# Hand-synchronised fused state-space scan and quantised FFN kernel: ordering the reuse of the shared PSUM work buffer between chunks

A Trainium2 kernel in raw Bass, reviewed for correctness before it was run.

## The reference

~~~python
import numpy as np
import jax
import jax.numpy as jnp
def _softmax(x, axis=-1):
    return jax.nn.softmax(x, axis=axis)
def _gelu(x):
    return jax.nn.gelu(x, approximate=True)
def _silu(x):
    return jax.nn.silu(x)
def _sigmoid(x):
    return jax.nn.sigmoid(x)
def _layernorm(x, axis=-1, eps=1e-05):
    m = jnp.mean(x, axis=axis, keepdims=True)
    v = jnp.var(x, axis=axis, keepdims=True)
    return (x - m) / jnp.sqrt(v + eps)
def _scatter_add(tgt, idx, src, axis=0):
    return tgt.at[idx].add(src)
def _segment_sum(src, seg, n):
    return jax.ops.segment_sum(src, seg, n)
kernel_name = 'mk_seq_postln_d1_jaxref_r4_719219'
def setup_inputs(seed: int=0):
    np.random.seed(seed)
    _w = jnp.asarray
    def _L0_attn_setup():
        import jax, jax.numpy as jnp
        import numpy as np
        D_MODEL, D_STATE, DT_RANK = (256, 16, 64)
        B_SZ, T_LEN = (2, 512)
        key = jax.random.key(seed)
        k1, k2, k3, k4 = jax.random.split(key, 4)
        x = jax.random.normal(k1, (B_SZ, T_LEN, D_MODEL), dtype=jnp.float32)
        W_xproj = jax.random.normal(k2, (DT_RANK + 2 * D_STATE, D_MODEL), dtype=jnp.float32) / np.sqrt(D_MODEL)
        W_dt = 0.01 * jax.random.normal(k3, (D_MODEL, DT_RANK), dtype=jnp.float32)
        b_dt = jax.random.uniform(k4, (D_MODEL,), dtype=jnp.float32, minval=-np.log(D_STATE), maxval=np.log(D_STATE))
        A_log = jnp.log(jnp.arange(1, D_STATE + 1, dtype=jnp.float32))[None, :].repeat(D_MODEL, axis=0)
        Dp = jnp.ones((D_MODEL,), dtype=jnp.float32)
        return {'x': x, 'W_xproj': W_xproj, 'W_dt': W_dt, 'b_dt': b_dt, 'A_log': A_log, 'Dp': Dp}
    _L0_attn_in = _L0_attn_setup()
    def _L0_ffn_setup():
        import jax, jax.numpy as jnp
        import numpy as np
        DIM = 256
        HIDDEN = 768
        SCALE = 1.0 / 127.0
        def _dequant(w_int, dtype):
            return w_int.astype(dtype) * jnp.asarray(SCALE, dtype)
        key = jax.random.key(seed)
        k_x, k_g, k_u, k_d = jax.random.split(key, 4)
        x = jax.random.normal(k_x, (4, 512, DIM), dtype=jnp.float32)
        w_gate = jax.random.randint(k_g, (HIDDEN, DIM), -127, 128, dtype=jnp.int32)
        w_up = jax.random.randint(k_u, (HIDDEN, DIM), -127, 128, dtype=jnp.int32)
        w_down = jax.random.randint(k_d, (DIM, HIDDEN), -127, 128, dtype=jnp.int32)
        return {'x': x, 'w_gate': w_gate, 'w_up': w_up, 'w_down': w_down}
    _L0_ffn_in = _L0_ffn_setup()
    _d = {'L0_attn_x': _L0_attn_in['x'], 'L0_attn_W_xproj': _L0_attn_in['W_xproj'], 'L0_attn_W_dt': _L0_attn_in['W_dt'], 'L0_attn_b_dt': _L0_attn_in['b_dt'], 'L0_attn_A_log': _L0_attn_in['A_log'], 'L0_attn_Dp': _L0_attn_in['Dp'], 'L0_ffn_w_gate': _L0_ffn_in['w_gate'], 'L0_ffn_w_up': _L0_ffn_in['w_up'], 'L0_ffn_w_down': _L0_ffn_in['w_down']}
    _x0 = _d['L0_attn_x']
    _d['L0_attn_x'] = jax.random.normal(jax.random.fold_in(jax.random.key(seed), 1), (16, 1024, 256), dtype=_x0.dtype)
    del _x0
    return _d
def reference(L0_attn_x, L0_attn_W_xproj, L0_attn_W_dt, L0_attn_b_dt, L0_attn_A_log, L0_attn_Dp, L0_ffn_w_gate, L0_ffn_w_up, L0_ffn_w_down):
    def _L0_attn_ref(x, W_xproj, W_dt, b_dt, A_log, Dp):
        import jax, jax.numpy as jnp
        import numpy as np
        D_MODEL, D_STATE, DT_RANK = (256, 16, 64)
        B_SZ, T_LEN = (2, 512)
        dt_rank = W_dt.shape[1]
        d_s = A_log.shape[1]
        xz = jnp.einsum('btd,pd->btp', x, W_xproj)
        dt_raw = xz[..., :dt_rank]
        Bm = xz[..., dt_rank:dt_rank + d_s]
        Cm = xz[..., dt_rank + d_s:]
        dt = jax.nn.softplus(jnp.einsum('btr,dr->btd', dt_raw, W_dt) + b_dt)
        A = -jnp.exp(A_log)
        dA = jnp.exp(dt[..., None] * A)
        dBx = dt[..., None] * Bm[:, :, None, :] * x[..., None]
        def step(h, inp):
            dA_t, dBx_t, C_t = inp
            h = dA_t * h + dBx_t
            y = jnp.einsum('bds,bs->bd', h, C_t)
            return (h, y)
        h0 = jnp.zeros((x.shape[0], x.shape[2], d_s), dtype=x.dtype)
        _, ys = jax.lax.scan(step, h0, (dA.transpose(1, 0, 2, 3), dBx.transpose(1, 0, 2, 3), Cm.transpose(1, 0, 2)))
        out = ys.transpose(1, 0, 2)
        return out + Dp * x
    def _L0_ffn_ref(x, w_gate, w_up, w_down):
        import jax, jax.numpy as jnp
        import numpy as np
        DIM = 256
        HIDDEN = 768
        SCALE = 1.0 / 127.0
        def _dequant(w_int, dtype):
            return w_int.astype(dtype) * jnp.asarray(SCALE, dtype)
        wg = _dequant(w_gate, x.dtype)
        wu = _dequant(w_up, x.dtype)
        wd = _dequant(w_down, x.dtype)
        gate = jnp.einsum('bsd,hd->bsh', x, wg)
        up = jnp.einsum('bsd,hd->bsh', x, wu)
        h = jax.nn.silu(gate) * up
        return jnp.einsum('bsh,dh->bsd', h, wd)
    x = L0_attn_x
    x = _layernorm(x + _L0_attn_ref(x, L0_attn_W_xproj, L0_attn_W_dt, L0_attn_b_dt, L0_attn_A_log, L0_attn_Dp), axis=-1)
    x = _layernorm(x + _L0_ffn_ref(x, L0_ffn_w_gate, L0_ffn_w_up, L0_ffn_w_down), axis=-1)
    return x
_drawn_inputs = setup_inputs
def setup_inputs(seed=0):
    import zlib
    import numpy as np
    out = dict(_drawn_inputs(seed))
    spreads = {'L0_attn_Dp': (1.0, 0.2)}
    factors = {}
    for name, (base, spread) in spreads.items():
        noise = np.random.default_rng([zlib.crc32(name.encode()), seed]).standard_normal(out[name].shape)
        drawn = base * np.exp(spread * noise) if base else spread * noise
        out[name] = jnp.asarray(drawn.astype(out[name].dtype))
    for name, factor in factors.items():
        out[name] = (out[name] * factor).astype(out[name].dtype)
    return out
~~~

## The kernel before

This version failed with a data race:

~~~text
PsumBankConflict: PSUM bank conflict (core 0): PE WRITE(p_m) and the earlier DVE READ(p_m) both use PSUM bank 6, partitions 0-31, and nothing orders them: the earlier instruction is DVE instruction #8 and engine PE is only synchronized with DVE instructions through #7. Two engines may not access one 2048-byte PSUM bank within the same 32-partition quadrant at the same time, reads included and whether or not their bytes overlap (here partitions 0-127 on DVE and 0-127 on PE): the bank is one single-ported RAM per partition and the hardware does not arbitrate. On trn2 the NEFF runs to completion and NRT reports TRAINIUM_NC_ERROR_TYPE_PSUM_COLLISION (NRT_EXEC_COMPLETED_WITH_ERR, code 1004), a colliding read can return corrupted data and a colliding Activation or DVE write is mostly dropped; measured for every pairing of a PE write, an Activation read or write and a DVE read or write in one block, clean across quadrants and across banks. Order the two with a semaphore wait, or put them on different banks. (neuron-cc's scheduler fences such pairs, in a pass concourse does not run; Tile serializes the accesses to each PSUM bank.)
[cut]
~~~

~~~python
from contextlib import ExitStack
import concourse.bass as bass
from concourse import mybir
P = 128
F32 = mybir.dt.float32
BF16 = mybir.dt.bfloat16
F16 = mybir.dt.float16
I32 = mybir.dt.int32
ALU = mybir.AluOpType
ACT = mybir.ActivationFunctionType
T = 512
EPS = 1e-5
QUANT = 127.0
X1_SCALE = 2.0 ** 11
H_SCALE = 2.0 ** -1
POOL_STATES = (0, 2, 4, 6, 8, 10, 12, 14)
B_AHEAD = 2
Y_LAG = 2
def mamba_ffn_block(nc, x, w_xproj, w_dt, b_dt, a_log, d_skip, w_gate, w_up, w_down, out):
    BATCH, SEQ, D = x.shape
    N = a_log.shape[1]
    R = w_dt.shape[1]
    HID = w_gate.shape[0]
    DH = D // P
    NH = HID // P
    TT = T // P
    CHUNKS = BATCH * SEQ // T
    BC = 2 * N
    assert DH == 2 and SEQ == 2 * T and CHUNKS >= 4 and N == 16 and NH == 6 and R == 64 and BC == 32
    NP = len(POOL_STATES)
    ND = N - NP
    assert NP % 2 == 0
    x_chunks = x.rearrange("b (h k p) d -> (b h) p k d", p=P, k=TT)
    out_chunks = out.rearrange("b (h k p) d -> (b h) p k d", p=P, k=TT)
    with ExitStack() as ctx:
        def sb(name, shape, dt):
            return ctx.enter_context(nc.sbuf_tensor(name, shape, dt))
        def ps(name, shape):
            return ctx.enter_context(nc.psum_tensor(name, shape, F32))
        def sem(name):
            return ctx.enter_context(nc.semaphore(name))
        ident = sb("ident", [P, P], F32)
        selector = sb("selector", [3 * BC, BC, P], BF16)
        neg_a = sb("neg_a", [P, DH, N], F32)
        a_raw = sb("a_raw", [P, DH, N], F32)
        skip_raw = sb("skip_raw", [P, DH], F32)
        skip1 = sb("skip1", [P, DH], F32)
        skip_diag = sb("skip_diag", [P, DH, P], F32)
        w_xproj_rows = sb("w_xproj_rows", [R + BC, D], F32)
        w_dt_rows = sb("w_dt_rows", [P, DH, R], F32)
        wt_rank = sb("wt_rank", [P, DH, R], F32)
        wt_bc = sb("wt_bc", [P, DH, 3 * BC], F32)
        wt_dt = sb("wt_dt", [R + 1, DH, P], F32)
        w_int = sb("w_int", [P, 3, NH * D], I32)
        w_float = sb("w_float", [P, 3, NH * D], F32)
        wt_gate = sb("wt_gate", [P, DH, HID], F16)
        wt_up = sb("wt_up", [P, DH, HID], F16)
        wt_down = sb("wt_down", [P, NH, D], F16)
        eps_tile = sb("eps_tile", [P, TT], F32)
        neg_half = sb("neg_half", [P, TT], F32)
        neg_one = sb("neg_one", [P, TT], F32)
        x_in = sb("x_in", [P, TT, D], F32)
        x_t = sb("x_t", [P, 2, DH, T], F32)
        rank_t = sb("rank_t", [R + 1, T], F32)
        bc_parts = sb("bc_parts", [3 * BC, 2, T], BF16)
        bc_rest = sb("bc_rest", [3 * BC, T], F32)
        bc_mid = sb("bc_mid", [BC, T], BF16)
        sp_abs = sb("sp_abs", [P, DH, T], F32)
        sp_exp = sb("sp_exp", [P, DH, T], F32)
        sp_log = sb("sp_log", [P, DH, T], F32)
        dt = sb("dt", [P, 2, DH, T], F32)
        u = sb("u", [P, 2, DH, T], F32)
        b_bc = sb("b_bc", [P, 2, T], F32)
        c_bc = sb("c_bc", [P, 2, T], F32)
        ub = sb("ub", [P, 4, DH, T], F32)
        h = sb("h", [P, 4, DH, T], F32)
        h_carry = sb("h_carry", [P, N, DH], F32)
        z = sb("z", [P, DH, T], F32)
        x1 = sb("x1", [P, TT, D], F32)
        x1_t = sb("x1_t", [P, 2, DH, T], F16)
        tanh_g = sb("tanh_g", [P, T], F32)
        silu_g = sb("silu_g", [P, T], F32)
        hid = sb("hid", [P, 2, T], F32)
        hid16 = sb("hid16", [P, 2, NH, T], F16)
        res = sb("res", [P, TT, D], F32)
        res_n = sb("res_n", [P, TT, D], F32)
        stats = sb("stats", [P, 2, TT, 6], F32)
        mean_var = sb("mean_var", [P, 2, TT, 2], F32)
        var_eps = sb("var_eps", [P, 2, TT], F32)
        rstd = sb("rstd", [P, 2, TT], F32)
        neg_mean = sb("neg_mean", [P, 2, TT], F32)
        shift = sb("shift", [P, 2, TT], F32)
        p_da = ps("p_da", [P, DH, T])
        p_y = ps("p_y", [P, DH, T])
        p_b = ps("p_b", [P, T])
        p_c = ps("p_c", [P, T])
        p_m = ps("p_m", [P, 2, T])
        p_m_flat = p_m[:, :, :].rearrange("p a t -> p (a t)")
        p_m_tok = p_m[:, :, :].rearrange("p a (k d) -> p (a k) d", d=D)
        s_small_in = sem("s_small_in")
        s_w_in = sem("s_w_in")
        s_x_in = sem("s_x_in")
        s_out = sem("s_out")
        s_fill = sem("s_fill")
        s_const = sem("s_const")
        s_ones = sem("s_ones")
        s_wfloat = sem("s_wfloat")
        s_wt_ps = sem("s_wt_ps")
        s_wt = sem("s_wt")
        s_a_exp = sem("s_a_exp")
        s_neg_a = sem("s_neg_a")
        s_skip1 = sem("s_skip1")
        s_skip_diag = sem("s_skip_diag")
        s_xt_ps = sem("s_xt_ps")
        s_xt = sem("s_xt")
        s_proj_ps = sem("s_proj_ps")
        s_part1 = sem("s_part1")
        s_rank = sem("s_rank")
        s_rest = sem("s_rest")
        s_part2 = sem("s_part2")
        s_parts = sem("s_parts")
        s_dt_ps = sem("s_dt_ps")
        s_sp_abs = sem("s_sp_abs")
        s_sp_exp = sem("s_sp_exp")
        s_sp_log = sem("s_sp_log")
        s_dt = sem("s_dt")
        s_u = sem("s_u")
        s_b_ps = sem("s_b_ps")
        s_b = sem("s_b")
        s_ub = sem("s_ub")
        s_da = sem("s_da")
        s_scan = sem("s_scan")
        s_carry = sem("s_carry")
        s_c_ps = sem("s_c_ps")
        s_c = sem("s_c")
        s_hc_dve = sem("s_hc_dve")
        s_hc_pool = sem("s_hc_pool")
        s_y = sem("s_y")
        s_z = sem("s_z")
        s_zt_ps = sem("s_zt_ps")
        s_stats = sem("s_stats")
        s_mean = sem("s_mean")
        s_ln_a = sem("s_ln_a")
        s_ln_b = sem("s_ln_b")
        s_ln = sem("s_ln")
        s_x1 = sem("s_x1")
        s_x1t_ps = sem("s_x1t_ps")
        s_x1_hi = sem("s_x1_hi")
        s_x1_lo = sem("s_x1_lo")
        s_gu_ps = sem("s_gu_ps")
        s_tanh = sem("s_tanh")
        s_silu = sem("s_silu")
        s_hid = sem("s_hid")
        s_hid_hi = sem("s_hid_hi")
        s_hid_lo = sem("s_hid_lo")
        s_o_ps = sem("s_o_ps")
        s_res = sem("s_res")
        s_out_ready = sem("s_out_ready")
        block = ctx.enter_context(nc.Block())
        def wait(eng, s, value):
            if not isinstance(value, int) or value > 0:
                eng.wait_ge(s, value)
        def units(c, s):
            return N * c + (s + 1)
        def wait_hc(eng, c, s):
            if s in POOL_STATES:
                wait(eng, s_hc_pool, NP * c + (POOL_STATES.index(s) + 1))
            else:
                wait(eng, s_hc_dve, ND * c + (sum(q not in POOL_STATES for q in range(s)) + 1))
        def wait_c_read(eng, c, s):
            if s in POOL_STATES:
                wait(eng, s_c, NP * c + (POOL_STATES.index(s) + 1))
            else:
                wait_hc(eng, c, s)
        def unit_at(c, s, k, par):
            if s + k < 0:
                return c - 1, s + k + N, 1 - par
            if s + k >= N:
                return c + 1, s + k - N, 1 - par
            return c, s + k, par
        def over_chunks(eng, step):
            step(0, 0, 0, False, True, True)
            with eng.Fori(0, CHUNKS // 2 - 1) as i:
                step(2 * i + 1, 1, i, True, True, True)
                step(2 * i + 2, 0, i + 1, True, True, True)
            step(CHUNKS - 1, 1, CHUNKS // 2 - 1, True, True, False)
            step(CHUNKS, 0, CHUNKS // 2, True, False, False)
        SMALL_LOADS = 6
        @block.sync
        def _(sp):
            sp.dma_start(x_in[:, :, :], x_chunks[0]).then_inc(s_x_in, 16)
            sp.dma_start(w_xproj_rows[:, :], w_xproj).then_inc(s_small_in, 16)
            sp.dma_start(w_dt_rows[:, :, :], w_dt.rearrange("(h p) r -> p h r", p=P)).then_inc(s_small_in, 16)
            sp.dma_start(wt_dt[R:R + 1, :, :],
                         b_dt.rearrange("(a h p) -> a h p", a=1, p=P)).then_inc(s_small_in, 16)
            sp.dma_start(a_raw[:, :, :], a_log.rearrange("(h p) n -> p h n", p=P)).then_inc(s_small_in, 16)
            for q in range(DH):
                sp.dma_start(skip_raw[:, q:q + 1],
                             d_skip[q * P:(q + 1) * P].rearrange("(p a) -> p a", a=1)).then_inc(s_small_in, 16)
            sp.dma_start(w_int[:, 0, :].rearrange("p (j d) -> p j d", d=D),
                         w_gate.rearrange("(j p) d -> p j d", p=P)).then_inc(s_w_in, 16)
            sp.dma_start(w_int[:, 1, :].rearrange("p (j d) -> p j d", d=D),
                         w_up.rearrange("(j p) d -> p j d", p=P)).then_inc(s_w_in, 16)
            sp.dma_start(w_int[:, 2, :].rearrange("p (q f) -> p q f", q=DH),
                         w_down.rearrange("(q p) f -> p q f", p=P)).then_inc(s_w_in, 16)
            wait(sp, s_xt_ps, 1)
            sp.dma_start(x_in[:, :, :], x_chunks[1]).then_inc(s_x_in, 16)
            def store(c):
                wait(sp, s_out_ready, c + 1)
                sp.dma_start(out_chunks[bass.ds(c, 1)].rearrange("a p k d -> (a p) k d"),
                             res_n[:, :, :]).then_inc(s_out, 16)
            def load(c):
                wait(sp, s_xt_ps, c)
                sp.dma_start(x_in[:, :, :],
                             x_chunks[bass.ds(c, 1)].rearrange("a p k d -> (a p) k d")).then_inc(s_x_in, 16)
            with sp.Fori(0, CHUNKS - 2) as i:
                load(i + 2)
                store(i)
            store(CHUNKS - 2)
            store(CHUNKS - 1)
            sp.wait_ge(s_out, 16 * CHUNKS)
        @block.gpsimd
        def _(pool):
            nc.gpsimd.memset(ident[:, :], 0.0).then_inc(s_fill, 1)
            nc.gpsimd.memset(selector[:, :, :], 0.0).then_inc(s_fill, 1)
            nc.gpsimd.memset(eps_tile[:, :], EPS)
            nc.gpsimd.memset(neg_half[:, :], -0.5)
            nc.gpsimd.memset(neg_one[:, :], -1.0)
            pool.wait_ge(s_fill, 2)
            nc.gpsimd.affine_select(out=ident[:, :], in_=ident[:, :], compare_op=ALU.not_equal, fill=1.0,
                                    base=0, pattern=[[-1, P]], channel_multiplier=1).then_inc(s_const, 1)
            for part in range(3):
                pool.wait_ge(s_const, part + 1)
                nc.gpsimd.affine_select(out=selector[:, :, :], in_=selector[:, :, :], compare_op=ALU.not_equal,
                                        fill=1.0, base=-BC * part, pattern=[[-1, BC], [0, P]],
                                        channel_multiplier=1).then_inc(s_const, 1)
            def third_part(c, par):
                wait(pool, s_part2, 2 * (c + 1))
                nc.gpsimd.tensor_tensor(bc_parts[0:BC, par, :], bc_rest[0:BC, :], bc_mid[:, :],
                                        ALU.subtract).then_inc(s_parts, 1)
            def u_of(c, par):
                wait(pool, s_dt, c + 1)
                nc.gpsimd.tensor_tensor(u[:, par, :, :], dt[:, par, :, :], x_t[:, par, :, :],
                                        ALU.mult).then_inc(s_u, 1)
            def times_b(c, s, par):
                wait(pool, s_u, c + 1)
                wait(pool, s_b, units(c, s))
                wait(pool, s_scan, 2 * units(c, s) - 2 * 4)
                nc.gpsimd.tensor_tensor(ub[:, s % 4, :, :], u[:, par, :, :],
                                        b_bc[:, s % 2:s % 2 + 1, :].broadcast_to([P, DH, T]),
                                        ALU.mult).then_inc(s_ub, 1)
            def times_c(c, s, par, batch):
                i = POOL_STATES.index(s)
                wait(pool, s_c, NP * c + (i + 1))
                wait(pool, s_scan, 2 * units(c, s))
                if par == 0:
                    wait(pool, s_carry, units(batch, s))
                nc.gpsimd.tensor_tensor(h[:, s % 4, :, :], h[:, s % 4, :, :],
                                        c_bc[:, i % 2:i % 2 + 1, :].broadcast_to([P, DH, T]),
                                        ALU.mult).then_inc(s_hc_pool, 1)
            def norm_scalars(k, done, count):
                wait(pool, s_mean, count)
                nc.gpsimd.tensor_tensor(var_eps[:, k, :], mean_var[:, k, :, 1], eps_tile[:, :],
                                        ALU.add).then_inc(s_ln_a, 1)
                nc.gpsimd.tensor_tensor(neg_mean[:, k, :], mean_var[:, k, :, 0], neg_one[:, :],
                                        ALU.mult).then_inc(s_ln_a, 1)
                wait(pool, s_ln_a, 2 * count)
                nc.gpsimd.tensor_tensor(rstd[:, k, :], var_eps[:, k, :], neg_half[:, :],
                                        ALU.pow).then_inc(s_ln_b, 1)
                wait(pool, s_ln_b, count)
                nc.gpsimd.tensor_tensor(shift[:, k, :], neg_mean[:, k, :], rstd[:, k, :],
                                        ALU.mult).then_inc(s_ln, 1)
            def low_half(c, j):
                wait(pool, s_hid_hi, NH * c + (j + 1))
                nc.gpsimd.tensor_tensor(hid16[:, 1, j, :], hid[:, j % 2, :], hid16[:, 0, j, :],
                                        ALU.subtract).then_inc(s_hid_lo, 1)
            third_part(0, 0)
            u_of(0, 0)
            for s in range(B_AHEAD):
                times_b(0, s, 0)
            def step(c, par, batch, prev, core, nxt):
                for s in range(N):
                    if core:
                        ca, sa, pa = unit_at(c, s, B_AHEAD, par)
                        if sa >= B_AHEAD or nxt:
                            times_b(ca, sa, pa)
                    if prev and s == 3:
                        norm_scalars(0, s_ln, 2 * (c - 1) + 1)
                    if prev and s == 15:
                        norm_scalars(1, s_ln, 2 * (c - 1) + 2)
                    if nxt and s == 3:
                        third_part(c + 1, 1 - par)
                    if nxt and s == 6:
                        u_of(c + 1, 1 - par)
                    if prev and 8 <= s < 8 + NH:
                        low_half(c - 1, s - 8)
                    cb, sb_, pb = unit_at(c, s, -1, par)
                    if (core and s > 0 or prev and s == 0) and sb_ in POOL_STATES:
                        times_c(cb, sb_, pb, batch if s > 0 else batch - (1 - par))
            over_chunks(pool, step)
        @block.scalar
        def _(act):
            act.wait_ge(s_small_in, 16 * SMALL_LOADS)
            nc.scalar.activation(neg_a[:, :, :], a_raw[:, :, :], ACT.Exp).then_inc(s_a_exp, 1)
            act.wait_ge(s_wt_ps, 1)
            nc.scalar.copy(wt_rank[:, :, :], p_m[:, 0, 0:DH * (R + BC)].rearrange(
                "p (q r) -> p q r", q=DH)[:, :, 0:R]).then_inc(s_wt, 1)
            for part in range(3):
                nc.scalar.copy(wt_bc[:, :, part * BC:(part + 1) * BC],
                               p_m[:, 0, 0:DH * (R + BC)].rearrange(
                                   "p (q r) -> p q r", q=DH)[:, :, R:R + BC]).then_inc(s_wt, 1)
            nc.scalar.copy(wt_dt[0:R, :, :], p_m[0:R, 1, 0:DH * P].rearrange(
                "p (q r) -> p q r", q=DH)).then_inc(s_wt, 1)
            act.wait_ge(s_neg_a, 1)
            act.wait_ge(s_skip1, 1)
            act.wait_ge(s_const, 1)
            for q in range(DH):
                nc.scalar.mul(skip_diag[:, q, :], ident[:, :], skip1[:, q:q + 1]).then_inc(s_skip_diag, 1)
            dsts = ([wt_gate[:, q, :] for q in range(DH)] + [wt_up[:, q, :] for q in range(DH)]
                    + [wt_down[:, 3 * q:3 * q + 3, :].rearrange("p j d -> p (j d)") for q in range(2)])
            for n, dst in enumerate(dsts):
                act.wait_ge(s_wt_ps, n + 2)
                nc.scalar.copy(dst, p_m_flat[:, 0:HID]).then_inc(s_wt, 1)
            def x_out(c, par):
                wait(act, s_xt_ps, c + 1)
                nc.scalar.copy(x_t[:, par, :, :], p_m[:, :, :]).then_inc(s_xt, 1)
            def proj_out(c, par):
                wait(act, s_proj_ps, c + 1)
                nc.scalar.copy(rank_t[0:R, :], p_m[0:R, 1, :]).then_inc(s_rank, 1)
                nc.scalar.copy(bc_parts[:, par, :], p_m[0:3 * BC, 0, :]).then_inc(s_part1, 1)
            def second_parts(c, par):
                wait(act, s_rest, c + 1)
                nc.scalar.copy(bc_parts[BC:2 * BC, par, :], bc_rest[BC:2 * BC, :]).then_inc(s_part2, 1)
                nc.scalar.copy(bc_mid[:, :], bc_rest[0:BC, :]).then_inc(s_part2, 1)
            def softplus(c):
                wait(act, s_dt_ps, c + 1)
                nc.scalar.activation(sp_abs[:, :, :], p_m[:, :, :], ACT.Abs).then_inc(s_sp_abs, 1)
                wait(act, s_sp_abs, c + 1)
                nc.scalar.activation(sp_exp[:, :, :], sp_abs[:, :, :], ACT.Exp, scale=-1.0).then_inc(s_sp_exp, 1)
                wait(act, s_sp_exp, c + 1)
                nc.scalar.activation(sp_log[:, :, :], sp_exp[:, :, :], ACT.Ln, bias=1.0).then_inc(s_sp_log, 1)
            def b_out(c, s):
                wait(act, s_b_ps, units(c, s))
                wait(act, s_ub, units(c, s) - 2)
                nc.scalar.copy(b_bc[:, s % 2, :], p_b[:, :]).then_inc(s_b, 1)
            def c_out(c, s):
                i = POOL_STATES.index(s)
                wait(act, s_c_ps, units(c, s))
                wait(act, s_hc_pool, NP * c + (i + 1) - 2)
                nc.scalar.copy(c_bc[:, i % 2, :], p_c[:, :]).then_inc(s_c, 1)
            def decay(c, s, par, q):
                wait(act, s_dt, c + 1)
                wait(act, s_scan, 2 * units(c, s) - 2 + q - 1)
                nc.scalar.activation(p_da[:, q, :], dt[:, par, q, :], ACT.Exp,
                                     scale=neg_a[:, q, s:s + 1]).then_inc(s_da, 1)
            def z_out(c):
                wait(act, s_y, N * (c + 1))
                nc.scalar.copy(z[:, :, :], p_y[:, :, :]).then_inc(s_z, 1)
            def norm1(c):
                wait(act, s_zt_ps, c + 1)
                wait(act, s_ln, 2 * c + 1)
                for k in range(TT):
                    nc.scalar.activation(x1[:, k, :], p_m_tok[:, k, :], ACT.Identity, bias=shift[:, 0, k:k + 1],
                                         scale=rstd[:, 0, k:k + 1]).then_inc(s_x1, 1)
            def x1_high(c):
                wait(act, s_x1t_ps, c + 1)
                nc.scalar.mul(x1_t[:, 0, :, :], p_m[:, :, :], X1_SCALE).then_inc(s_x1_hi, 1)
            def tanh_of(c, j):
                wait(act, s_gu_ps, NH * c + (j + 1))
                nc.scalar.activation(tanh_g[:, :], p_m[:, 0, :], ACT.Tanh,
                                     scale=0.5 / (QUANT * X1_SCALE)).then_inc(s_tanh, 1)
            def high_half(c, j):
                wait(act, s_hid, NH * c + (j + 1))
                nc.scalar.copy(hid16[:, 0, j, :], hid[:, j % 2, :]).then_inc(s_hid_hi, 1)
            def norm2(c):
                wait(act, s_ln, 2 * c + 2)
                wait(act, s_res, 2 * (c + 1))
                wait(act, s_out, 16 * c)
                for k in range(TT):
                    ins = nc.scalar.activation(res_n[:, k, :], res[:, k, :], ACT.Identity,
                                               bias=shift[:, 1, k:k + 1], scale=rstd[:, 1, k:k + 1])
                ins.then_inc(s_out_ready, 1)
            x_out(0, 0)
            proj_out(0, 0)
            second_parts(0, 0)
            softplus(0)
            for s in range(B_AHEAD):
                b_out(0, s)
            for q in range(DH):
                decay(0, 0, 0, q)
            def step(c, par, batch, prev, core, nxt):
                for s in range(N):
                    cb, sb_, _ = unit_at(c, s, -1, par)
                    if (core and s > 0 or prev and s == 0) and sb_ in POOL_STATES:
                        c_out(cb, sb_)
                    if core:
                        ca, sa, _ = unit_at(c, s, B_AHEAD, par)
                        if sa >= B_AHEAD or nxt:
                            b_out(ca, sa)
                        ce, se, pe_ = unit_at(c, s, 1, par)
                        if se > 0 or nxt:
                            for q in range(DH):
                                decay(ce, se, pe_, q)
                    if nxt and s == 0:
                        x_out(c + 1, 1 - par)
                    if prev and s == 1:
                        z_out(c - 1)
                    if nxt and s == 1:
                        proj_out(c + 1, 1 - par)
                    if nxt and s == 2:
                        second_parts(c + 1, 1 - par)
                    if prev and s == 3:
                        norm1(c - 1)
                    if prev and s == 4:
                        x1_high(c - 1)
                    if nxt and s == 5:
                        softplus(c + 1)
                    if prev and 7 <= s < 7 + NH:
                        high_half(c - 1, s - 7)
                    if prev and 6 <= s < 6 + NH:
                        tanh_of(c - 1, s - 6)
                    if prev and s == 15:
                        norm2(c - 1)
            over_chunks(act, step)
        @block.vector
        def _(dve):
            nc.vector.memset(rank_t[R:R + 1, :], 1.0).then_inc(s_ones, 1)
            dve.wait_ge(s_a_exp, 1)
            nc.vector.tensor_scalar_mul(neg_a[:, :, :], neg_a[:, :, :], -1.0).then_inc(s_neg_a, 1)
            nc.vector.tensor_scalar_add(skip1[:, :], skip_raw[:, :], 1.0).then_inc(s_skip1, 1)
            dve.wait_ge(s_w_in, 16 * 3)
            for n in range(3):
                nc.vector.tensor_copy(w_float[:, n, :], w_int[:, n, :]).then_inc(s_wfloat, 1)
            def rest(c, par):
                wait(dve, s_proj_ps, c + 1)
                wait(dve, s_part1, c + 1)
                nc.vector.tensor_tensor(bc_rest[:, :], p_m[0:3 * BC, 0, :], bc_parts[:, par, :],
                                        ALU.subtract).then_inc(s_rest, 1)
            def dt_of(c, par):
                wait(dve, s_sp_log, c + 1)
                nc.vector.scalar_tensor_tensor(dt[:, par, :, :], p_m[:, :, :], 0.0, sp_log[:, :, :],
                                               ALU.max, ALU.add).then_inc(s_dt, 1)
            def scan(c, s, par, batch, q):
                wait(dve, s_da, 2 * units(c, s) - 1 + q)
                if q == 0:
                    wait(dve, s_ub, units(c, s))
                    wait(dve, s_y, units(c, s) - 4)
                if par == 0:
                    initial = 0.0
                else:
                    initial = h_carry[:, s, q:q + 1]
                    if q == 0:
                        wait(dve, s_carry, units(batch, s))
                nc.vector.tensor_tensor_scan(h[:, s % 4, q, :], p_da[:, q, :], ub[:, s % 4, q, :], initial,
                                             ALU.mult, ALU.add).then_inc(s_scan, 1)
            def carry(c, s):
                wait(dve, s_scan, 2 * units(c, s))
                nc.vector.tensor_copy(h_carry[:, s, :], h[:, s % 4, :, T - 1]).then_inc(s_carry, 1)
            def times_c(c, s):
                wait(dve, s_c_ps, units(c, s))
                wait(dve, s_scan, 2 * units(c, s))
                nc.vector.tensor_tensor(h[:, s % 4, :, :], h[:, s % 4, :, :],
                                        p_c[:, :].rearrange("p (a t) -> p a t", a=1).broadcast_to([P, DH, T]),
                                        ALU.mult).then_inc(s_hc_dve, 1)
            def norm_stats(k, src):
                for t in range(TT):
                    nc.vector.bn_stats(stats[:, k, t, :], src[:, t, :]).then_inc(s_stats, 1)
            def norm_mean(k):
                for t in range(TT):
                    ins = nc.vector.bn_aggr(mean_var[:, k, t, :], stats[:, k, t, :])
                ins.then_inc(s_mean, 1)
            def x1_low(c):
                wait(dve, s_x1_hi, c + 1)
                nc.vector.scalar_tensor_tensor(x1_t[:, 1, :, :], p_m[:, :, :], X1_SCALE, x1_t[:, 0, :, :],
                                               ALU.mult, ALU.subtract).then_inc(s_x1_lo, 1)
            def silu_of(c, j):
                wait(dve, s_tanh, NH * c + (j + 1))
                nc.vector.scalar_tensor_tensor(silu_g[:, :], tanh_g[:, :], 1.0, p_m[:, 0, :],
                                               ALU.add, ALU.mult).then_inc(s_silu, 1)
            def hidden(c, j):
                wait(dve, s_silu, NH * c + (j + 1))
                if j >= 2:
                    wait(dve, s_hid_lo, NH * c + (j - 1))
                nc.vector.scalar_tensor_tensor(hid[:, j % 2, :], p_m[:, 1, :],
                                               H_SCALE / (2.0 * QUANT * QUANT * X1_SCALE * X1_SCALE),
                                               silu_g[:, :], ALU.mult, ALU.mult).then_inc(s_hid, 1)
            def residual(c):
                for a in range(2):
                    wait(dve, s_o_ps, 2 * c + (a + 1))
                    nc.vector.scalar_tensor_tensor(
                        res[:, 2 * a:2 * a + 2, :], p_m_tok[:, 2 * a:2 * a + 2, :], 1.0 / (QUANT * H_SCALE),
                        x1[:, 2 * a:2 * a + 2, :], ALU.mult, ALU.add).then_inc(s_res, 1)
            rest(0, 0)
            dt_of(0, 0)
            def step(c, par, batch, prev, core, nxt):
                for s in range(N):
                    if nxt and s == 2:
                        rest(c + 1, 1 - par)
                    if prev and s == 3:
                        wait(dve, s_zt_ps, c)
                        norm_stats(0, p_m_tok)
                    if prev and s == 5:
                        x1_low(c - 1)
                    if nxt and s == 6:
                        dt_of(c + 1, 1 - par)
                    if prev and s == 15:
                        residual(c - 1)
                    if core:
                        scan(c, s, par, batch, 0)
                    if prev and s == 15:
                        wait(dve, s_res, 2 * c)
                        norm_stats(1, res)
                    if prev and s in (3, 15):
                        wait(dve, s_stats, TT * (2 * (c - 1) + (1 if s == 3 else 2)))
                    if core:
                        scan(c, s, par, batch, 1)
                    if prev and s in (3, 15):
                        norm_mean(0 if s == 3 else 1)
                    if prev and 7 <= s < 7 + NH:
                        silu_of(c - 1, s - 7)
                    cb, sb_, pb = unit_at(c, s, -1, par)
                    if core and s > 0 or prev and s == 0:
                        if pb == 0:
                            carry(cb, sb_)
                        if sb_ not in POOL_STATES:
                            times_c(cb, sb_)
                    if prev and 7 <= s < 7 + NH:
                        hidden(c - 1, s - 7)
            over_chunks(dve, step)
        @block.tensor
        def _(pe):
            pe.wait_ge(s_const, 4)
            pe.wait_ge(s_small_in, 16 * SMALL_LOADS)
            for q in range(DH):
                nc.tensor.transpose(p_m[:, 0, q * (R + BC):(q + 1) * (R + BC)],
                                    w_xproj_rows[:, q * P:(q + 1) * P], ident[0:R + BC, 0:R + BC])
            for q in range(DH):
                ins = nc.tensor.transpose(p_m[0:R, 1, q * P:(q + 1) * P], w_dt_rows[:, q, :], ident[:, :])
            ins.then_inc(s_wt_ps, 1)
            pe.wait_ge(s_wt, 5)
            w_tiles = [w_float[:, n, :].rearrange("p (j d) -> p j d", d=D) for n in range(2)]
            w_down_tiles = w_float[:, 2, :].rearrange("p (q f) -> p q f", q=DH)
            pe.wait_ge(s_wfloat, 3)
            for n in range(4):
                if n:
                    pe.wait_ge(s_wt, 5 + n)
                for j in range(NH):
                    ins = nc.tensor.transpose(p_m_flat[:, j * P:(j + 1) * P],
                                              w_tiles[n // DH][:, j, (n % DH) * P:(n % DH + 1) * P], ident[:, :])
                ins.then_inc(s_wt_ps, 1)
            for n in range(2):
                pe.wait_ge(s_wt, 9 + n)
                for j in range(3):
                    for q in range(DH):
                        ins = nc.tensor.transpose(
                            p_m_flat[:, (DH * j + q) * P:(DH * j + q + 1) * P],
                            w_down_tiles[:, q, (3 * n + j) * P:(3 * n + j + 1) * P], ident[:, :])
                ins.then_inc(s_wt_ps, 1)
            pe.wait_ge(s_wt, 11)
            def x_transposed(c):
                wait(pe, s_x_in, 16 * (c + 1))
                wait(pe, s_res, 2 * (c - 1))
                for q in range(DH):
                    for k in range(TT):
                        ins = nc.tensor.transpose(p_m[:, q, k * P:(k + 1) * P],
                                                  x_in[:, k, q * P:(q + 1) * P], ident[:, :])
                ins.then_inc(s_xt_ps, 1)
            def project(c, par):
                wait(pe, s_xt, c + 1)
                for q in range(DH):
                    nc.tensor.matmul(p_m[0:R, 1, :], wt_rank[:, q, :], x_t[:, par, q, :],
                                     start=(q == 0), stop=(q == DH - 1))
                for q in range(DH):
                    ins = nc.tensor.matmul(p_m[0:3 * BC, 0, :], wt_bc[:, q, :], x_t[:, par, q, :],
                                           start=(q == 0), stop=(q == DH - 1))
                ins.then_inc(s_proj_ps, 1)
            def project_dt(c):
                wait(pe, s_rank, c + 1)
                wait(pe, s_rest, c + 1)
                for q in range(DH):
                    ins = nc.tensor.matmul(p_m[:, q, :], wt_dt[:, q, :], rank_t[:, :], start=True, stop=True)
                ins.then_inc(s_dt_ps, 1)
            def broadcast_b(c, s, par):
                wait(pe, s_parts, c + 1)
                wait(pe, s_b, units(c, s) - 1)
                nc.tensor.matmul(p_b[:, :], selector[:, s, :], bc_parts[:, par, :],
                                 start=True, stop=True).then_inc(s_b_ps, 1)
            def broadcast_c(c, s, par):
                cb, sb_, _ = unit_at(c, s, -1, par)
                if not (isinstance(cb, int) and cb < 0):
                    wait_c_read(pe, cb, sb_)
                nc.tensor.matmul(p_c[:, :], selector[:, N + s, :], bc_parts[:, par, :],
                                 start=True, stop=True).then_inc(s_c_ps, 1)
            def sum_states(c, s, par):
                if s == 0:
                    wait(pe, s_z, c)
                    for q in range(DH):
                        nc.tensor.matmul(p_y[:, q, :], skip_diag[:, q, :], x_t[:, par, q, :],
                                         start=True, stop=False)
                wait_hc(pe, c, s)
                for q in range(DH):
                    ins = nc.tensor.matmul(p_y[:, q, :], ident[:, :], h[:, s % 4, q, :],
                                           start=False, stop=(s == N - 1))
                ins.then_inc(s_y, 1)
            def z_transposed(c):
                wait(pe, s_z, c + 1)
                for k in range(TT):
                    for q in range(DH):
                        ins = nc.tensor.transpose(p_m_tok[:, k, q * P:(q + 1) * P],
                                                  z[:, q, k * P:(k + 1) * P], ident[:, :])
                ins.then_inc(s_zt_ps, 1)
            def x1_transposed(c):
                wait(pe, s_x1, TT * (c + 1))
                for q in range(DH):
                    for k in range(TT):
                        ins = nc.tensor.transpose(p_m[:, q, k * P:(k + 1) * P],
                                                  x1[:, k, q * P:(q + 1) * P], ident[:, :])
                ins.then_inc(s_x1t_ps, 1)
            def gate_up(c, j):
                if j == 0:
                    wait(pe, s_x1_lo, c + 1)
                else:
                    wait(pe, s_hid, NH * c + j)
                for a, w in enumerate((wt_gate, wt_up)):
                    for n in range(2 * DH):
                        ins = nc.tensor.matmul(p_m[:, a, :], w[:, n % DH, j * P:(j + 1) * P],
                                               x1_t[:, n // DH, n % DH, :],
                                               start=(n == 0), stop=(n == 2 * DH - 1))
                ins.then_inc(s_gu_ps, 1)
            def down(c):
                wait(pe, s_hid_lo, NH * (c + 1))
                for k in range(TT):
                    for n in range(2 * NH):
                        ins = nc.tensor.matmul(p_m_tok[:, k, :], hid16[:, n // NH, n % NH, k * P:(k + 1) * P],
                                               wt_down[:, n % NH, :], start=(n == 0), stop=(n == 2 * NH - 1))
                    if k % 2:
                        ins.then_inc(s_o_ps, 1)
            x_transposed(0)
            project(0, 0)
            pe.wait_ge(s_ones, 1)
            project_dt(0)
            for s in range(B_AHEAD):
                broadcast_b(0, s, 0)
            def step(c, par, batch, prev, core, nxt):
                for s in range(N):
                    cy, sy, py = unit_at(c, s, -Y_LAG, par)
                    if core and s >= Y_LAG or prev and s < Y_LAG:
                        sum_states(cy, sy, py)
                    if core:
                        ca, sa, pa = unit_at(c, s, B_AHEAD, par)
                        if sa >= B_AHEAD or nxt:
                            broadcast_b(ca, sa, pa)
                        broadcast_c(c, s, par)
                    if nxt and s == 0:
                        x_transposed(c + 1)
                    if nxt and s == 1:
                        project(c + 1, 1 - par)
                    if prev and s == 2:
                        if nxt:
                            wait(pe, s_rank, c + 2)
                            wait(pe, s_rest, c + 2)
                        z_transposed(c - 1)
                    if prev and s == 4:
                        x1_transposed(c - 1)
                    if nxt and s == 5:
                        if prev:
                            wait(pe, s_x1_lo, c)
                        project_dt(c + 1)
                    if prev and 6 <= s < 6 + NH:
                        if nxt and s == 6:
                            wait(pe, s_dt, c + 2)
                        gate_up(c - 1, s - 6)
                    if prev and s == 14:
                        down(c - 1)
            over_chunks(pe, step)
_INS = ['L0_attn_x', 'L0_attn_W_xproj', 'L0_attn_W_dt', 'L0_attn_b_dt', 'L0_attn_A_log', 'L0_attn_Dp',
        'L0_ffn_w_gate', 'L0_ffn_w_up', 'L0_ffn_w_down']
def kernel(**inputs):
    import numpy as _np
    import concourse.bacc as _bacc
    from concourse import mybir as _mybir
    from concourse.bass_utils import run_bass_kernel_spmd as _run
    nc = _bacc.Bacc("TRN2", target_bir_lowering=False, num_devices=1)
    arrays, args = {}, []
    for name in _INS:
        a = _np.ascontiguousarray(inputs[name])
        arrays[f"in_{name}"] = a
        args.append(nc.dram_tensor(f"in_{name}", a.shape, _mybir.dt.from_np(a.dtype), kind="ExternalInput").ap())
    out = nc.dram_tensor("out_x", inputs['L0_attn_x'].shape, _mybir.dt.float32, kind="ExternalOutput").ap()
    mamba_ffn_block(nc, *args, out)
    r = _run(nc, [arrays], core_ids=[0])
    return r.results[0]["out_x"]
~~~

## The change

The kernel pipelines 512-token chunks: each step scans one chunk, prepares the next and finishes norm, FFN and store of the previous one, the last two sharing the two-bank PSUM buffer `p_m`. The change orders the first overlapped input transpose, chunk 1, behind the vector engine's last read of `p_m` in preparing chunk 0 by waiting on `s_dt`. Later chunks keep the wait on `s_res`, the completion count of the FFN residual reads, before `p_m` is overwritten.

~~~diff
--- before.py
+++ after.py
@@ -558,9 +558,12 @@
                 ins.then_inc(s_wt_ps, 1)
             pe.wait_ge(s_wt, 11)
             def x_transposed(c):
                 wait(pe, s_x_in, 16 * (c + 1))
-                wait(pe, s_res, 2 * (c - 1))
+                if isinstance(c, int) and c == 1:
+                    wait(pe, s_dt, 1)
+                else:
+                    wait(pe, s_res, 2 * (c - 1))
                 for q in range(DH):
                     for k in range(TT):
                         ins = nc.tensor.transpose(p_m[:, q, k * P:(k + 1) * P],
                                                   x_in[:, k, q * P:(q + 1) * P], ident[:, :])
~~~

## The check

The check is the build for the chip, then a run in the instruction-level simulator with its race detector on. The run must end, and the outputs must be finite and agree with the reference within bounds. The ways it can end:

A. it passes
B. a data race: two accesses to the same memory (SBUF, PSUM or DRAM) that nothing orders, a PSUM bank conflict among them
C. a semaphore race: a wait that different increments can meet, or an increment or clear that is not ordered with a wait and can change what the wait sees
D. deadlock or hang: instructions wait on each other for ever, whether the build finds the cycle, the simulator stops, or the run times out
E. NaN or inf turns up in an output or on the way
F. wrong values: finite, but they differ from the reference by more than the check allows
G. a read of memory that was never written or still holds another tile's data, or an access out of bounds
H. the build refuses the kernel: no space, an operand or instruction that the hardware rules do not allow, or a check of the builder such as low-precision accumulation
I. the chip stops the program with an error

## The review, before the run

**The reported conflict.** DVE instruction #8 is `dt_of(0, 0)`: one memset, two scalar operations, three weight copies, `rest`, then `dt_of`. It reads both banks of `p_m`. `x_transposed(1)` used to wait on `s_res` for 0, which `wait` drops. In `step(0, ...)`, `c` is a Python int, so the new branch is taken and `wait(pe, s_dt, 1)` is emitted. `dt_of` waits on `s_sp_log`, so ACT's Abs read of `p_m` is covered transitively. Nothing in `dt_of(0)` depends on PE work after the prologue, so this wait is met. This conflict is closed.

**Step 0 after the new wait.**
- `p_m` is safe. `x_out(1)` orders `project(1)` through `s_xt`. `proj_out` and `rest` order `project_dt(1)` through `s_rank` and `s_rest`, and `rest` itself waited on `s_part1`.
- `p_da` is safe. Decay of unit u, half q waits for `s_scan` 2u-3+q, exactly the scan of unit u-1, half q.
- `p_b` and `b_bc` are safe through `s_b` at units-1 and `s_ub` at units-2.
- `p_c` and `c_bc` are safe through `wait_c_read` and `s_hc_pool` two Pool states back.
- `h` and `ub` have four slots and are safe through `s_y` units-4 and `s_scan` 2·units-8. Pool's in-place multiply also waits for `s_carry`.
- `bc_rest` and `bc_mid` reuse is ordered transitively through `s_parts`, `s_b_ps` and `s_ub`.
- `x_in` is reloaded only after `s_xt_ps`, so one load is in flight on `s_x_in`. The other load semaphores are waited on only at their full totals.
- `s_wt` reaches 5 + 6 = 11, as PE expects.

**Least trusted place: the `else` branch, `wait(pe, s_res, 2 * (c - 1))`.** The argument is the chunk being transposed, one ahead of the step. `residual` is the only incrementer of `s_res`, twice per chunk, so `residual(k)` leaves it at 2(k+1). Step c runs `residual(c - 1)` at `s == 15`.

Step c also calls `x_transposed(c + 1)` at `s == 0`, which waits for 2((c+1)-1) = 2c. That is the count after `residual(c - 1)`, fifteen units later in the same step. At the start of step c only `residual(c - 2)` can be done, which gives 2(c-1). In the argument's terms the reachable value is 2(c-2).

**Step 1, first loop trip, i = 0.**
- PE at `s == 0` runs `sum_states(0, 14)`, `broadcast_b(1, 2)` and `broadcast_c(1, 0)`, then `x_transposed(2)`. Here `c` is a loop expression, so `isinstance(c, int)` is false and the wait is `s_res >= 2`. `s_res` is 0.
- The two increments come from DVE's `residual(0)` at `s == 15` of step 1. It needs `s_o_ps` from `down(0)`, which PE issues at `s == 14` of step 1, behind the blocked wait.
- ACT stops in `x_out(2)` on `s_xt_ps >= 3`. DVE stops at the latest in `rest(2)` on `s_proj_ps >= 3`. Sync stops in `store(0)` on `s_out_ready >= 1`. No engine can move.

The cycle is PE wait, DVE residual, PE down. It does not depend on timing, and no other increment of `s_res` exists. The previous version stopped in step 0 before reaching it.

**Other ways to fail.** The edit adds an ordinary semaphore wait and no new operand or allocation; the previous version already built. Later norm and FFN work is never reached, so its numerics cannot show first. The step 0 accesses above leave no unordered PSUM pair, which matters because the Trainium skill's PSUM page forbids two engines touching one bank and quadrant together, even on different bytes.

A correct form would wait for 2(c-2), the residual of the step before, and would also order chunk 2 behind `dt_of(1)`.

Chances: A 2%, B 4%, C 1%, D 90%, E 0.5%, F 1%, G 0.5%, H 0.5%, I 0.5%.

Forecast: D

## The result

The version failed with a data race.

~~~text
RaceCondition: Single-core race (core 0)
WRITE(h) without proper synchronization with prior op READ(h) which is DVE instruction #17, but this WRITE is only synchronized with DVE instructions through #12.
Prior Instruction I-2238 : DVE TensorCopy wait:S[s_scan]>=4 out=[dt.float32@h_carry_set+2:[[32, 128], [1, 2]]] in=[dt.float32@h_set+1535:[[4096, 128], [512, 2]]]  update:S[s_carry]++1
Current Instruction I-2241 : DVE TensorTensor wait:S[s_scan]>=4 out=[dt.float32@h_set+1024:[[4096, 128], [1, 1024]]] in=[dt.float32@h_set+1024:[[4096, 128], [1, 1024]], dt.float32@p_c_set:[[512, 128], [0, 2], [1, 512]]] op=AluOpType.mult  update:S[s_hc_dve]++1
~~~

## The repair

A later version passed the same check. Against the failing version:

~~~diff
--- before.py
+++ after.py
@@ -296,7 +296,7 @@
                         low_half(c - 1, s - 8)
                     cb, sb_, pb = unit_at(c, s, -1, par)
                     if (core and s > 0 or prev and s == 0) and sb_ in POOL_STATES:
-                        times_c(cb, sb_, pb, batch if s > 0 else batch - (1 - par))
+                        times_c(cb, sb_, pb, batch)
             over_chunks(pool, step)
         @block.scalar
         def _(act):
@@ -456,9 +456,11 @@
             def carry(c, s):
                 wait(dve, s_scan, 2 * units(c, s))
                 nc.vector.tensor_copy(h_carry[:, s, :], h[:, s % 4, :, T - 1]).then_inc(s_carry, 1)
-            def times_c(c, s):
+            def times_c(c, s, par, batch):
                 wait(dve, s_c_ps, units(c, s))
                 wait(dve, s_scan, 2 * units(c, s))
+                if par == 0:
+                    wait(dve, s_carry, units(batch, s))
                 nc.vector.tensor_tensor(h[:, s % 4, :, :], h[:, s % 4, :, :],
                                         p_c[:, :].rearrange("p (a t) -> p a t", a=1).broadcast_to([P, DH, T]),
                                         ALU.mult).then_inc(s_hc_dve, 1)
@@ -507,6 +509,10 @@
                         residual(c - 1)
                     if core:
                         scan(c, s, par, batch, 0)
+                    cb, sb_, pb = unit_at(c, s, -1, par)
+                    last_unit = core and s > 0 or prev and s == 0
+                    if last_unit and pb == 0:
+                        carry(cb, sb_)
                     if prev and s == 15:
                         wait(dve, s_res, 2 * c)
                         norm_stats(1, res)
@@ -518,12 +524,8 @@
                         norm_mean(0 if s == 3 else 1)
                     if prev and 7 <= s < 7 + NH:
                         silu_of(c - 1, s - 7)
-                    cb, sb_, pb = unit_at(c, s, -1, par)
-                    if core and s > 0 or prev and s == 0:
-                        if pb == 0:
-                            carry(cb, sb_)
-                        if sb_ not in POOL_STATES:
-                            times_c(cb, sb_)
+                    if last_unit and sb_ not in POOL_STATES:
+                        times_c(cb, sb_, pb, batch)
                     if prev and 7 <= s < 7 + NH:
                         hidden(c - 1, s - 7)
             over_chunks(dve, step)
@@ -559,10 +561,8 @@
             pe.wait_ge(s_wt, 11)
             def x_transposed(c):
                 wait(pe, s_x_in, 16 * (c + 1))
-                if isinstance(c, int) and c == 1:
-                    wait(pe, s_dt, 1)
-                else:
-                    wait(pe, s_res, 2 * (c - 1))
+                wait(pe, s_dt, c)
+                wait(pe, s_res, 2 * (c - 2))
                 for q in range(DH):
                     for k in range(TT):
                         ins = nc.tensor.transpose(p_m[:, q, k * P:(k + 1) * P],
~~~

## Which parts matter

Each of these was run through the same check:

- only the part of the repair at lines 299 to 299 (from `times_c(cb, sb_, pb, batch if s > 0 else batch - (1 - par))`) of the failing version: failed with a data race, as before
- only the part of the repair at lines 510 to 510 (from `if prev and s == 15:`) of the failing version: failed with a data race ("RaceCondition: Single-core race (core 0) / WRITE(h_carry) without proper synchronization with prior op WRITE(h_carry) which is DVE instruction #12, but this WRITE is only synchronized with DVE instructions through #10. / Prior Instruction I-2226 : DVE TensorCopy wait:S[s_scan]>=2 out=[dt.float32@h_carry_set:[[32, 128], [1, 2]]] in=[dt.float32@h_set+511:[[4096, 128], [512, 2]]]  update:S[s_carry]++1")
- only the part of the repair at lines 562 to 565 (from `if isinstance(c, int) and c == 1:`) of the failing version: failed with a data race, as before
- the repair without its part at lines 299 to 299 (from `times_c(cb, sb_, pb, batch if s > 0 else batch - (1 - par))`) of the failing version: passed the check
- the repair without its part at lines 562 to 565 (from `if isinstance(c, int) and c == 1:`) of the failing version: deadlocked ("DeadlockException: Deadlock detected! / simulate(): machine quiescent with 30 timeline(s) still parked — deadlock: /   core 0 I-1192: parked on SemWait { wait: SyncWait { sync_type: semaphore, id: 114, ant_name: Some("s_xt_ps"), wait_mode: sem_ge_reg, wait_value: None, wait_reg: Some("Activation_tmp_1189") }, receive_overhead_ns: 8 }")

## Why

**The fault.** Two neighbouring Vector instructions touch one slot of `h`, and no wait orders them. In `step` for the vector engine, `carry(cb, sb_)` is followed at once by `times_c(cb, sb_)` when the state is not in `POOL_STATES`. `carry` reads the last column of the slot, `h[:, s % 4, :, T - 1]`. `times_c` overwrites the whole slot in place. Its waits are `wait(dve, s_c_ps, units(c, s))` and `wait(dve, s_scan, 2 * units(c, s))`, and neither says that `carry` has finished.

**The count.**
- DVE #1 to #8 are the memset, two scalar operations, three weight copies, `rest(0, 0)` and `dt_of(0, 0)`.
- Step 0, `s == 0`: two scans, #9 and #10.
- `s == 1`: two scans, #11 and #12, then `carry(0, 0)`, #13. State 0 belongs to Pool, so there is no `times_c`.
- `s == 2`: `rest(1)` #14, two scans #15 and #16, `carry(0, 1)` #17, `times_c(0, 1)` #18.

The message fits. Slot 1 starts at 1024, so column 511 is `h_set+1535`, the first of the two addresses per partition that #17 reads, and #18 writes from `h_set+1024`. `wait:S[s_scan]>=4` is met by the fourth scan, #12, hence "through #12". The Pool twin of `times_c` does have the missing line: `wait(pool, s_carry, units(batch, s))`.

The `x_transposed` edit did not create this race. The earlier version stopped on `p_m` before reaching #17.

**What removes it.** The new lines in the DVE `times_c`, `if par == 0: wait(dve, s_carry, units(batch, s))`, are the cure by reading. `carry` is the only incrementer of `s_carry`, once per state of each even chunk. So `units(batch, s)` is exactly this state's copy; for state 1 of chunk 0 it is 2. This is a real completion wait, not a way of hiding the access from the checker.

The repair also moves `carry` between the two scans, so one scan lies between the copy and the wait on it. Without the wait the move would leave the pair unordered, because `times_c` would still wait only on `s_c_ps` and `s_scan`. The smallest cure is therefore the wait with its arguments, without the move: not run.

The run of the part at line 510 alone does not test the move. It leaves the old `carry` in place, so each copy is issued twice. The race it reports is between copy #12 and its duplicate, which waits only for `s_scan` 2, that is, through #10.

**What has nothing to do with this race.**
- Line 299, the Pool call: alone it failed as before, and the repair without it passed. At `s == 0` the state is 15, which is not a Pool state, so `times_c` is never called there and the `else` arm that the repair removes was never taken.
- Lines 562 to 565, `x_transposed`: alone they failed as before. They cure a second fault, since the repair without them deadlocked.

In that deadlock PE, at `s == 0` of step 1, waits in `x_transposed(2)` for `s_res` 2. The increments come from `residual(0)`, at `s == 15` of step 1 on DVE. That needs `down(0)`, which PE issues at `s == 14`, behind its own wait. The one parked wait printed, on `s_xt_ps` with an Activation register, fits ACT waiting for that transpose.

**Not settled.** No run separates the wait in `times_c` from the moved `carry`, so the division of credit between them rests on reading.

## On a chip

Harm is unlikely but not ruled out: `carry` reads two elements per partition, and `times_c`, the next Vector instruction, writes column 511 only after 511 others. The Trainium skill's "VectorE: DVE Perf Modes" page calls the pause after an operation no data-visibility fence, but the same-engine hazard it measured is a read after a write, not a write after a read. For this pair nothing measured is shown.

## The review in hindsight

The review named a real second fault, the deadlock in `x_transposed`, and even its remedy; the run without lines 562 to 565 bears it out. It missed the race that comes a step earlier.

The step that went wrong is: "`h` and `ub` have four slots and are safe through `s_y` units-4 and `s_scan` 2·units-8. Pool's in-place multiply also waits for `s_carry`." That covers reuse of a slot four units later and the Pool multiply. It does not cover the Vector engine's own in-place multiply on odd states; that this one was ordered behind `carry` was assumed without a line.

Setting the two `times_c` bodies side by side would have shown it: Pool's has the `s_carry` wait, DVE's has only `s_c_ps` and `s_scan`, and in `step` it directly follows `carry` on the same slot. Everything before the predicted hang also had to be clean for D to come first, and step 0 was closed with the pair of `carry` and the Vector `times_c` left out.

## What to carry to other kernels

In hand-synchronised code, treat two instructions on one engine like two engines, the tensor engine's matmuls and transposes apart: check that an in-place overwrite has a wait or an explicit drain that covers, directly or through other waits, the completion of every earlier reader of the slot; a wait on the producer of the data does not by itself cover those readers. When a helper exists in two versions for two engines, compare their waits line by line. When a change gets past one failure, recheck all the code that the earlier stop kept from running, and before forecasting a later hang, close every access that precedes it.
